# A change to a kernel

A Trainium2 kernel in Tile. Each change is traced through the code before it is run; then its result is given, and at the end why.

## The reference

~~~python
import numpy as np
import jax
import jax.numpy as jnp
def _softmax(x, axis=-1):
    return jax.nn.softmax(x, axis=axis)
def _gelu(x):
    return jax.nn.gelu(x, approximate=True)
def _silu(x):
    return jax.nn.silu(x)
def _sigmoid(x):
    return jax.nn.sigmoid(x)
def _layernorm(x, axis=-1, eps=1e-05):
    m = jnp.mean(x, axis=axis, keepdims=True)
    v = jnp.var(x, axis=axis, keepdims=True)
    return (x - m) / jnp.sqrt(v + eps)
def _scatter_add(tgt, idx, src, axis=0):
    return tgt.at[idx].add(src)
def _segment_sum(src, seg, n):
    return jax.ops.segment_sum(src, seg, n)
kernel_name = 'mk_gnn_resnorm_d1_gnn_r8_b32963'
def setup_inputs(seed: int=0):
    np.random.seed(seed)
    _w = jnp.asarray
    def _rec_inputs():
        import jax
        import jax.numpy as jnp
        _gk = jax.random.key(seed)
        x = -0.000202 + 1 * jax.random.normal(jax.random.fold_in(_gk, 1), (6250, 128), jnp.float32)
        src = jax.random.randint(jax.random.fold_in(_gk, 2), (100000,), 0, 6250, jnp.int32)
        dst = jax.random.randint(jax.random.fold_in(_gk, 3), (100000,), 0, 6250, jnp.int32)
        _o = jnp.argsort(dst, stable=True)
        src = src[_o]
        dst = dst[_o]
        edge_attr_4 = 0.000714719 + 1.00021 * jax.random.normal(jax.random.fold_in(_gk, 11), (100000, 4), jnp.float32)
        return (x, src, dst, edge_attr_4)
    x, src, dst, edge_attr_4 = _rec_inputs()
    def _L0_gnn_setup():
        import jax, jax.numpy as jnp
        import numpy as np
        N = 6250
        E = 100000
        H = 128
        ED = 4
        def layer_norm(x, g, b, eps=1e-05):
            mu = jnp.mean(x, axis=-1, keepdims=True)
            var = jnp.mean(jnp.square(x - mu), axis=-1, keepdims=True)
            return (x - mu) * jax.lax.rsqrt(var + eps) * g + b
        key = jax.random.key(seed)
        ks = jax.random.split(key, 12)
        def lin(k, fan_in, fan_out):
            bound = 1.0 / np.sqrt(fan_in)
            kw, kb = jax.random.split(k)
            W = jax.random.uniform(kw, (fan_in, fan_out), minval=-bound, maxval=bound, dtype=jnp.float32)
            b = jax.random.uniform(kb, (fan_out,), minval=-bound, maxval=bound, dtype=jnp.float32)
            return (W, b)
        node_features = jax.random.normal(ks[0], (N, H), dtype=jnp.float32)
        edge_index = jax.random.randint(ks[1], (2, E), 0, N, dtype=jnp.int32)
        edge_features = jax.random.normal(ks[2], (E, ED), dtype=jnp.float32)
        mW1, mb1 = lin(ks[3], 2 * H + ED, H)
        mW2, mb2 = lin(ks[4], H, H)
        uW1, ub1 = lin(ks[5], 2 * H, H)
        uW2, ub2 = lin(ks[6], H, H)
        ln_g = jnp.ones((H,), dtype=jnp.float32)
        ln_b = jnp.zeros((H,), dtype=jnp.float32)
        return {'node_features': node_features, 'edge_features': edge_features, 'mW1': mW1, 'mb1': mb1, 'mW2': mW2, 'mb2': mb2, 'uW1': uW1, 'ub1': ub1, 'uW2': uW2, 'ub2': ub2, 'ln_g': ln_g, 'ln_b': ln_b, 'edge_index': edge_index}
    _L0_gnn_all = _L0_gnn_setup()
    _L0_gnn_in = {k: v for k, v in _L0_gnn_all.items() if k in ('mW1', 'mb1', 'mW2', 'mb2', 'uW1', 'ub1', 'uW2', 'ub2', 'ln_g', 'ln_b')}
    del _L0_gnn_all
    return {'x': x, 'src': src, 'dst': dst, 'edge_attr_4': edge_attr_4, 'L0_gnn_mW1': _L0_gnn_in['mW1'], 'L0_gnn_mb1': _L0_gnn_in['mb1'], 'L0_gnn_mW2': _L0_gnn_in['mW2'], 'L0_gnn_mb2': _L0_gnn_in['mb2'], 'L0_gnn_uW1': _L0_gnn_in['uW1'], 'L0_gnn_ub1': _L0_gnn_in['ub1'], 'L0_gnn_uW2': _L0_gnn_in['uW2'], 'L0_gnn_ub2': _L0_gnn_in['ub2'], 'L0_gnn_ln_g': _L0_gnn_in['ln_g'], 'L0_gnn_ln_b': _L0_gnn_in['ln_b']}
def reference(x, src, dst, edge_attr_4, L0_gnn_mW1, L0_gnn_mb1, L0_gnn_mW2, L0_gnn_mb2, L0_gnn_uW1, L0_gnn_ub1, L0_gnn_uW2, L0_gnn_ub2, L0_gnn_ln_g, L0_gnn_ln_b):
    import jax
    import jax.numpy as jnp
    def _L0_gnn_ref(node_features, edge_features, mW1, mb1, mW2, mb2, uW1, ub1, uW2, ub2, ln_g, ln_b, edge_index):
        import jax, jax.numpy as jnp
        import numpy as np
        N = 6250
        E = 100000
        H = 128
        ED = 4
        def layer_norm(x, g, b, eps=1e-05):
            mu = jnp.mean(x, axis=-1, keepdims=True)
            var = jnp.mean(jnp.square(x - mu), axis=-1, keepdims=True)
            return (x - mu) * jax.lax.rsqrt(var + eps) * g + b
        src = edge_index[0]
        dst = edge_index[1]
        msg_in = jnp.concatenate([node_features[src], node_features[dst], edge_features], axis=1)
        h = jax.nn.silu(msg_in @ mW1 + mb1)
        messages = h @ mW2 + mb2
        aggregated = jax.ops.segment_sum(messages, dst, num_segments=N)
        upd_in = jnp.concatenate([node_features, aggregated], axis=1)
        u = jax.nn.silu(upd_in @ uW1 + ub1)
        updated = u @ uW2 + ub2
        return layer_norm(node_features + updated, ln_g, ln_b)
    edge_index = jnp.stack([src, dst])
    x = _layernorm(x + _L0_gnn_ref(x, edge_attr_4, L0_gnn_mW1, L0_gnn_mb1, L0_gnn_mW2, L0_gnn_mb2, L0_gnn_uW1, L0_gnn_ub1, L0_gnn_uW2, L0_gnn_ub2, L0_gnn_ln_g, L0_gnn_ln_b, edge_index), axis=-1)
    return x
~~~

## The kernel

This version passes the check below. Parts that the changes do not touch are left out, as marked.

~~~python
from contextlib import ExitStack
from bisect import bisect_right
from math import ceil, floor, prod, sqrt
import concourse.bass as bass
import concourse.tile as tile
from concourse import mybir
from concourse.masks import make_identity
from concourse._compat import with_exitstack
F32 = mybir.dt.float32
I32 = mybir.dt.int32
F16 = mybir.dt.float16
BF16 = mybir.dt.bfloat16
AF = mybir.ActivationFunctionType
OP = mybir.AluOpType
AX = mybir.AxisListType
ENG = mybir.EngineType
PSUM = bass.MemoryType.PSUM
DRAM = bass.MemoryType.DRAM
P = 128
EPS = 1e-5
IN_RANGE = "indices of nodes, which the reference takes to be in range"
@with_exitstack
def kernel_body(
    ctx: ExitStack,
    tc: tile.TileContext,
    x: bass.AP,
    src: bass.AP,
    dst: bass.AP,
    edge_attr: bass.AP,
    mW1: bass.AP,
    mb1: bass.AP,
    mW2: bass.AP,
    mb2: bass.AP,
    uW1: bass.AP,
    ub1: bass.AP,
    uW2: bass.AP,
    ub2: bass.AP,
    ln_g: bass.AP,
    ln_b: bass.AP,
    out: bass.AP,
):
    nc = tc.nc
    N, H = x.shape
    E, ED = edge_attr.shape
    assert H == P and mW1.shape[0] == 2 * H + ED
    NT = -(-N // P)
    NP = NT * P
    G = 8
    GE = G * P
    NG = -(-E // GE)
    assert NG <= P
    W = 80
    WS = 112
    NW = NP + W
    AW = 768
    K1 = W + ED
    RB = 14
# ... lines 58 to 64 stand in the diff
    NC = 10
    EC = E // NC
    EQ = 80
    EJ = EC // EQ
    TI = -(-E // P)
    SQ = 112
    SK = NG * G // SQ
    assert NG % RB == 0 and EC * NC == E and EJ * EQ == EC and SQ * SK == NG * G
    BN = 4
    batches = [(BN * k, BN) for k in range(NT // BN - 1)]
    rest_t = NT - BN * len(batches)
    batches += [(NT - rest_t, rest_t - 2), (NT - 2, 2)]
# ... lines 77 to 90 stand in the diff
        return listed.index(g)
    def stage_of(g):
        return next((j for j, l in enumerate(listed) if l >= g), len(listed))
    def x_stage(k):
        return stage_of(G * k - G - LEAD)
    def made_for(g):
        stage = stage_of(g - 4) - 1 if g in by_sort else turn_of(g) - LEAD
        return max(k for k in range(NB) if k < 2 or x_stage(k) + 2 < stage)
    def ahead(g, n):
        i = listed.index(g) + n
        return listed[i] if i < len(listed) else NG
    def window(b, half):
        def edge(node, sign):
            q = node * GE / N
            return q + sign * (sqrt(16 * max(q - q * q / GE, 0.0) + SLACK) + 1.5)
        lo = max(floor(edge(b * P, -1)), half * HB)
        hi = min(ceil(edge(min(b * P + P - 1, N - 1), 1)) + 1, half * HB + HB)
        return lo, hi
    consts = ctx.enter_context(tc.tile_pool(name="consts", bufs=1))
    dram = ctx.enter_context(tc.tile_pool(name="dram", bufs=1, space=DRAM))
    def groups(n, g):
        return [(i, min(g, n - i)) for i in range(0, n, g)]
    def tiles_of(g):
        return min(G, TI - g * G)
    def batch_of(g):
        return next(k for k in range(NB) if g <= last[k])
    def bcast(name, row):
        t = consts.tile([P, H], F32, name=name)
        nc.sync.dma_start(t, row.rearrange("(o f) -> o f", o=1).to_broadcast([P, H]))
        return t
    work_at, product_at = [0], [None]
    def counted(ins, to, share=1.0):
        work_at.append(work_at[-1] + share * max(P, prod(to.shape[1:])))
        product_at.append(ins)
    def matmul(to, *operands, share=1.0, **flags):
        counted(nc.tensor.matmul(to, *operands, **flags), to, share)
    def transpose(to, *operands):
        counted(nc.tensor.transpose(to, *operands), to)
    edges = ExitStack()
    edges.enter_context(tc.manual_schedule())
    kept = edges.enter_context(tc.tile_pool(name="kept", bufs=1))
    gath = edges.enter_context(tc.tile_pool(name="gath", bufs=AHEAD + 2))
    work = edges.enter_context(tc.tile_pool(name="edge", bufs=2))
    node = edges.enter_context(tc.tile_pool(name="node", bufs=2))
    ps = edges.enter_context(tc.tile_pool(name="edge_ps", bufs=2, space=PSUM))
    ps1 = edges.enter_context(tc.tile_pool(name="one_ps", bufs=1, space=PSUM))
    start = ExitStack()
    first = start.enter_context(tc.tile_pool(name="first", bufs=1, side="right"))
    def wide():
        return ps.tile([P, G, P], F32, name="pre")
    def narrow():
        return ps1.tile([P, 2 * P], F32, name="pt")
    def bank():
        return ps1.tile([P, BN, P], F32, name="pn")
    src_l = first.tile([SQ, SK, P], I32, name="src_l")
    nf_e = E // P
    nc.sync.dma_start(src_l[:, 0, :], src[: SQ * P].rearrange("(p c) -> p c", c=P))
    nf = N // P
    w1 = consts.tile([P, 2, H], F32, name="w1")
    xs, xT = {}, {}
    def load_x(eng, k, pool, **kw):
        i0, n = batches[k]
        xs[k] = pool.tile([P, BN, H], F32, **kw)
        if i0 + n > nf:
            nc.vector.memset(xs[k][:, nf - i0, :], 0.0)
            eng.dma_start(xs[k][: N - nf * P, nf - i0, :], x[nf * P :])
        n = min(n, nf - i0)
        eng.dma_start(
            xs[k][:, :n, :], x[i0 * P : (i0 + n) * P].rearrange("(i p) c -> p i c", p=P)
        )
    def load_first(k):
# ... lines 162 to 164 left out
        else:
            load_x(eng, k, first, name="xf", bufs=NX)
# ... lines 167 to 174 left out
    w_row_i = first.tile([P, W], I32, name="w_row_i")
    nc.gpsimd.iota(w_row_i, pattern=[[1, W]], base=0, channel_multiplier=0)
    p_row_i = first.tile([P, G], I32, name="p_row_i")
# ... lines 178 to 180 left out
    src_0 = first.tile([SQ, P], F32, name="src_0")
# ... lines 182 to 187 left out
    sd = dram.tile([4, QN * GE], F16, name="sd")
# ... lines 189 to 191 left out
    def fetch(g):
# ... lines 193 to 195 left out
        for i in range(tiles_of(g)):
            ins = nc.gpsimd.indirect_dma_start(
                out=rows[g][:, i, :],
                out_offset=None,
                in_=x if g < RAW else tab_a[:, :],
                in_offset=bass.IndirectOffsetOnAxis(ap=src_i[:, g, i : i + 1], axis=0),
            )
            if (g > RAW or g < RAW and G * g + i > 2) and i % 2 == 0:
                paced.append((ins, g, i))
    fetch(0)
    floor_i = first.tile([1, NG], I32, name="floor_i")
    ceil_i = first.tile([1, (NB + 1) * G], I32, name="ceil_i")
# ... lines 208 to 213 left out
    pos_i = first.tile([R, P], I32, name="pos_i")
    nc.gpsimd.iota(pos_i, pattern=[[P, P]], base=0, channel_multiplier=P * P)
    for g in range(1, RAW):
        fetch(g)
    b1 = bcast("b1", mb1)
    dst_l = first.tile([P, GE], I32, name="dst_l")
    full, rest = divmod(E, GE)
    low = full // 32 * 32
    if rest:
        nc.vector.memset(dst_l[low:NG], N)
    nc.sync.dma_start(dst_l[:low], dst[: low * GE].rearrange("(p j) -> p j", j=GE))
    for k in range(low, full):
# ... lines 226 to 234 left out
    A = kept.tile([P, NT, H], F32, name="A")
# ... lines 236 to 241 left out
    part_i = first.tile([P, 1], I32, name="part_i")
    nc.vector.tensor_scalar(part_i, p_row_i[:, 0:1], 2, None, op0=OP.logical_shift_right)
    part = consts.tile([P, 1], F32, name="part")
    nc.vector.tensor_scalar(part, part_i, -float(S0 // ED), None, op0=OP.add)
# ... lines 246 to 259 left out
        t, c = deg_at(g)
        return t[:, c : c + 1]
    rel = consts.tile([P, NG, G], F32, name="rel")
    base_p = consts.tile([P, NG], F32, name="base_p")
    base_i = consts.tile([1, NG], I32, name="base_i")
    off_i = consts.tile([1, NG], I32, name="off_i")
    bad_i = consts.tile([1, 1], I32, name="bad_i")
    rel_s = consts.tile([P, QN, G], F32, name="rel_s")
    apart = first.tile([R, 1], F32, name="apart")
    def to_row(col, n):
        pt = narrow()
        transpose(pt[0:1, :n], col, ident[:n, :n])
        return pt[0:1, :n]
    parts = {}
    def halves():
        return bank().rearrange("p i f -> p (i f)"), selected()
    def lists_1():
        base_c = first.tile([NG, 1], F32, name="base_c")
        nc.vector.tensor_copy(base_c, dst_l[:, 0:1])
        rel_n = first.tile([P, GE], F32, name="rel_n")[:NG]
        nc.vector.tensor_scalar(rel_n, dst_l, base_c, None, op0=OP.subtract)
        parts.update(base_c=base_c, rel_n=rel_n)
        nc.vector.memset(floor_i[:, 0:1], 0)
        nc.vector.memset(floor_i[:, last[NB - 2] + 1 :], batches[NB - 1][0] * P)
        nc.vector.memset(ceil_i[:, 84 + G // 2 :], batches[NB - 1][0] * P - W)
        nc.vector.memset(ceil_i[:, 92 + G // 2 :], NP)
        for g in range(NG):
            k = made_for(g)
            usual = (g + G // 2) // G
            if k < usual and g >= G:
                nc.vector.memset(
                    ceil_i[:, g + G // 2 : g + G // 2 + 1],
                    sum(n for _, n in batches[: k + 1]) * P - W,
                )
    def lists_2():
        n = G // 2
        to = rel.rearrange("c g i -> c i g")
        for h, pt in enumerate(halves()):
            for i in range(n):
                at = (h * n + i) * P
                transpose(
                    pt[:, i * NG : (i + 1) * NG], parts["rel_n"][:, at : at + P], ident[:NG, :NG]
                )
            nc.vector.tensor_copy(
                to[:, h * n : h * n + n, :], pt[:, : n * NG].rearrange("c (i g) -> c i g", g=NG)
            )
        base_f = first.tile([1, NG], F32, name="base_f")
        nc.vector.tensor_copy(base_f, to_row(parts["base_c"], NG))
        parts["base_f"] = base_f
    def lists_3():
        base_f = parts["base_f"]
        p_b = narrow()
        matmul(p_b[:, :NG], ones[0:1, :], base_f, start=True, stop=True)
        nc.vector.tensor_scalar(base_p, p_b[:, :NG], p_col, None, op0=OP.add)
        off = first.tile([1, NG], F32, name="off")
        nc.vector.tensor_copy(off, floor_i)
        nc.vector.tensor_sub(off, base_f, off)
        nc.vector.tensor_scalar(off_i, off, 0.0, float(AW - W), op0=OP.max, op1=OP.min)
        lim = first.tile([1, NG], F32, name="lim")
        nc.vector.tensor_copy(lim, ceil_i[:, G // 2 : G // 2 + NG])
        nc.vector.tensor_tensor(base_i, base_f, lim, op=OP.min)
        parts.update(off=off, lim=lim)
    def rest_of_sources():
        src_n = first.tile([SQ, SK, P], F32, name="src_n")
        nc.vector.tensor_copy(src_n[:, : SK - 1], src_l[:, 1:])
        k0 = 1
        for n, pt in zip((4, SK - 5), halves()):
            for k in range(n):
# ... lines 328 to 352 stand in the diff
    ea_l = {}
    def attributes(c):
        t = turn.tile([EQ, EJ * ED], F32, name="ea_l")
        chunk = edge_attr[c * EC : (c + 1) * EC]
        nc.sync.dma_start(t, chunk.rearrange("(q j) d -> q (j d)", q=EQ))
        ea_l[c] = t
    def attribute_rows(c):
        t = turn.tile([EQ, ED, EJ], F32, name="ea_t")
        nc.scalar.copy(t, ea_l.pop(c).rearrange("q (j d) -> q d j", d=ED))
        to = ea_d[:, c * EC : (c + 1) * EC]
        nc.scalar.dma_start(to.rearrange("d (q j) -> q d j", q=EQ), t)
    def destinations(g):
        near[g] = work.tile([P, GE], I32, name="near")[:W]
        n = min(GE, E - g * GE)
        if n < GE:
            nc.vector.memset(near[g][:, n:], N)
        nc.sync.dma_start(
            near[g][:, :n],
            dst[g * GE : g * GE + n].rearrange("(o e) -> o e", o=1).to_broadcast([W, n]),
        )
    def by_node(t):
        return t[:NP].rearrange("(i p) f -> p i f", p=P)
    def turned_x(k, pt, pool, **kw):
        n = batches[k][1]
        for i in range(n):
            transpose(pt[:, i, :], xs[k][:, i, :], ident)
        xT[k] = pool.tile([P, BN * P], F32, **kw)
        nc.scalar.copy(xT[k][:, : n * P], pt[:, :n, :].rearrange("p i f -> p (i f)"))
    def product(k, part, pm):
        n = batches[k][1]
        for i in range(n):
            matmul(
                pm[:, i, :], xT[k][:, i * P : (i + 1) * P], w1[:, part, :], start=True, stop=True
            )
    def make_b(k):
        i0, n = batches[k]
        pm = bank()
        product(k, 1, pm)
        tb = node.tile([P, BN, H], F32, name="o")
        nc.vector.tensor_add(tb[:, :n], pm[:, :n], b1[:, None, :].to_broadcast([P, n, H]))
        nc.sync.dma_start(by_node(tab_b)[:, i0 : i0 + n, :], tb[:, :n])
    def make_a(k, pm):
        i0, n = batches[k]
        product(k, 0, pm)
        nc.vector.tensor_copy(A[:, i0 : i0 + n], pm[:, :n])
        nc.sync.dma_start(by_node(tab_a)[:, i0 : i0 + n, :], A[:, i0 : i0 + n])
    def turned_first(k):
        pt = wide()
        if k < 2:
            turned_x(k, pt, node, name="xT", bufs=3)
        else:
            turned_x(k, pt, first, name="xT", bufs=2)
        return pt
    nc.vector.memset(src_l[:, SK - 1, :], 0)
    kf = (nf_e - SQ) // SQ
    nc.sync.dma_start(
        src_l[:, 1 : 1 + kf, :],
        src[SQ * P : (1 + kf) * SQ * P].rearrange("(k p c) -> p k c", p=SQ, c=P),
    )
    q0 = nf_e - (1 + kf) * SQ
    if q0:
        nc.sync.dma_start(
            src_l[:q0, SK - 1, :],
            src[(1 + kf) * SQ * P : nf_e * P].rearrange("(p c) -> p c", c=P),
        )
    if E % P:
        nc.sync.dma_start(
            src_l[q0 : q0 + 1, SK - 1, : E - nf_e * P],
# ... lines 421 to 428 left out
    def fill_ends():
        zeros = first.tile([W, H], F32, name="zeros")
        nc.vector.memset(zeros, 0.0)
        nc.sync.dma_start(tab_b[NP:NW], zeros)
        pad = first.tile([ED, NG * GE - E], F32, name="pad")
# ... lines 434 to 457 left out
    def merged():
        pt = narrow()
        transpose(pt[:, :H], w2, ident)
        w2t = first.tile([P, H], F32, name="w2t")
        nc.scalar.copy(w2t, pt[:, :H])
        pw = narrow()
        matmul(pw[:, :H], w2t, u1[:, 1, :], start=True, stop=True)
        nc.scalar.copy(wc, pw[:, :H])
        pb = narrow()
        matmul(pb[0:1, :H], mb2_col, u1[:, 1, :], start=True, stop=True)
        nc.scalar.copy(bc_row, pb[0:1, :H])
# ... lines 469 to 483 left out
    def load_bases(g):
        for to, of, eng, top in ((bases, base_i, ENG.SP, NP), (offs, off_i, ENG.DVE, AW - W)):
            _, vals = nc.values_load_multi_w_load_instructions(
# ... lines 487 to 494 left out
    def load(g):
# ... lines 496 to 500 left out
        nc.sync.dma_start(mv[turn_of(g) % NM][:W], tab_b[bass.ds(bases[g], W), :])
        nc.sync.dma_start(stbuf[turn_of(g) % NST][W:K1], ea_d[:, g * GE : (g + 1) * GE])
    oh, pre, xg, h_s = {}, {}, {}, {}
    def matrices(g):
# ... lines 505 to 507 left out
        nc.vector.tensor_scalar(
            stbuf[turn_of(g) % NST][:W],
# ... lines 510 to 513 left out
            op1=OP.add,
            accum_out=deg_col(g),
        )
        oh[g] = ohbuf[turn_of(g) % NST]
# ... lines 518 to 523 left out
    def turned_rows(g):
# ... lines 525 to 528 left out
        xg[g] = first.tile([P, G, P], F32, name="xg", bufs=2)
        nc.scalar.copy(xg[g], px)
    def before_rows(g):
        if g >= NG:
            return
        raw = g < RAW
        pre[g] = wide()
        st = stbuf[turn_of(g) % NST].rearrange("k (i c) -> k i c", i=G)
        for i in range(tiles_of(g)):
            matmul(
                pre[g][:, i, :], st[:, i, :], mv[turn_of(g) % NM], start=True, stop=not raw
# ... lines 540 to 545 left out
    def hidden(g):
# ... lines 547 to 549 left out
        h = hbuf[turn_of(g) % 2]
        p = pre.pop(g)
        if g < RAW:
# ... lines 553 to 558 left out
    def sums(g):
        n = tiles_of(g)
        h, o = h_s.pop(g) if g in h_s else hbuf[turn_of(g) % 2], oh.pop(g)
# ... lines 562 to 575 left out
    def open_batch(k):
# ... lines 577 to 579 left out
        if k:
            width = batches[k - 1][1] * P
            c0 = AW - width
            nc.scalar.copy(acc[k][:, :c0], acc[k - 1][:, width:])
            nc.scalar.copy(deg[k][:, :c0], deg[k - 1][:, width:])
        nc.scalar.copy(acc[k][:, c0:], zero.to_broadcast([P, AW - c0]))
        nc.scalar.copy(deg[k][:, c0:], zero[0:1].to_broadcast([1, AW - c0]))
# ... lines 587 to 595 left out
    def add(g, pt):
# ... lines 597 to 628 left out
        py = bank()
# ... lines 630 to 667 left out
    def node_z(k, r):
        n = batches[k][1]
        y, z = y_sb.pop(k), z_sb[k]
        for i in range(n):
            nc.vector.scalar_tensor_tensor(
                z[:, i, :], y[:, i, :], r[:, 0, i : i + 1], z[:, i, :], op0=OP.mult, op1=OP.add
# ... lines 674 to 704 left out
    def turned_lists():
        picked = first.tile([P, QN, G], F32, name="picked")
        nc.vector.tensor_copy(picked, src_i[:, Q0 : Q0 + QN * QD : QD, :])
        pt = narrow()
        transpose(pt[:R, :P], picked.rearrange("c q i -> c (q i)"), ident)
        again = first.tile([P, QN, G], F32, name="picked")
        nc.vector.tensor_copy(again, rel[:, Q0 : Q0 + QN * QD : QD, :])
        transpose(pt[:R, P:], again.rearrange("c q i -> c (q i)"), ident)
        return pt
    def sort_steps():
        src_q = first.tile([R, P], I32, name="src_q")
        rel_i = first.tile([R, P], I32, name="rel_i")
        sign = first.tile([R, 5], F32, name="sign")
        keys = first.tile([R, 2, P], F32, name="keys")
        rel_q = first.tile([R, P], F32, name="rel_back")
        natural = first.tile([R, P], F32, name="natural")
# ... lines 721 to 723 left out
        def make():
# ... lines 725 to 728 left out
            bit = first.tile([R, 3], I32, name="bit")
            for k in range(3):
                nc.vector.tensor_scalar(
                    bit[:, k : k + 1], p_row_i[:R, 0:1], k, 1,
                    op0=OP.logical_shift_right, op1=OP.bitwise_and,
                )
            nc.vector.tensor_scalar(sign[:, :3], bit, 2.0, -1.0, op0=OP.mult, op1=OP.add)
            nc.vector.tensor_tensor(sign[:, 3:], sign[:, 0:2], sign[:, 1:3], op=OP.mult)
            nc.vector.tensor_scalar(src_q, pt[:R, :P], float(GE), None, op0=OP.add)
            nc.vector.tensor_copy(rel_i, pt[:R, P:])
# ... lines 739 to 742 left out
                natural.bitcast(I32), src_q, 18, rel_i,
                op0=OP.logical_shift_left, op1=OP.bitwise_or,
            )
            nc.vector.tensor_copy(keys[:, 0], natural)
        at = [0]
        def stage(d, turn, last):
            of = keys[:, at[0]]
            at[0] = 1 - at[0]
            to = natural if last else keys[:, at[0]]
            for u, op in ((0, OP.min), (1, OP.max)):
                nc.vector.tensor_tensor(cut(to, d, u), cut(of, d, 0), cut(of, d, 1, turn), op=op)
        def signed(s):
            nc.vector.tensor_scalar(natural, natural, sign[:, s : s + 1], None, op0=OP.mult)
        def across(x, turn):
            other = rel_q
            nc.vector.stream_shuffle(other, natural, [p ^ x for p in range(32)])
            nc.vector.scalar_tensor_tensor(
                natural, other[:, ::-1] if turn else other, -1.0, natural, op0=OP.mult, op1=OP.max
            )
        def plain():
            nc.vector.tensor_scalar(keys[:, at[0]], natural, sign[:, 0:1], None, op0=OP.mult)
        todo = [make]
        for level in range(1, 11):
            if level > 7:
                x = (1 << (level - 7)) - 1
                plan = [(x, True, level - 8)] + [(1 << k, False, k) for k in range(level - 9, -1, -1)]
                s = None
                for x, turn, k in plan:
                    todo.append(lambda c=k if s is None else 3 + k: signed(c))
                    s = k
                    todo.append(lambda x=x, turn=turn: across(x, turn))
                todo.append(plain)
            top = min(level, 7) - 1
            for d in range(top, -1, -1):
                turn = level <= 7 and d == top and d > 0
                last = level >= 7 and d == 0
                todo.append(lambda d=d, turn=turn, last=last: stage(d, turn, last))
        def spread():
            k = natural.bitcast(I32)
            U = first.tile([R, 4, P], I32, name="fields")
            for f, (by, mask) in enumerate(((18, GE - 1), (10, P - 1), (7, G - 1), (0, P - 1))):
                nc.vector.tensor_scalar(
                    U[:, f, :], k, by, mask, op0=OP.logical_shift_right, op1=OP.bitwise_and
                )
            V = first.tile([R, 4, P], F16, name="fields16")
            nc.vector.tensor_copy(V, U)
            nc.sync.dma_start(sd.rearrange("f (p c) -> p f c", c=P), V)
            nc.vector.tensor_copy(rel_q, U[:, 3])
        def turned_back():
            pt = narrow()
            transpose(pt[:, :R], rel_q, ident[:R, :R])
            nc.vector.tensor_copy(rel_s.rearrange("c q i -> c (q i)"), pt[:, :R])
        def distance():
            node_i = first.tile([R, P], I32, name="node_i")
            nc.vector.tensor_scalar(
                node_i, natural.bitcast(I32), 18, None, op0=OP.logical_shift_right
            )
            q = keys[:, 0]
            nc.vector.tensor_scalar(
                q, node_i, -float(GE), GE / N, op0=OP.add, op1=OP.mult
            )
            d = natural
            nc.vector.scalar_tensor_tensor(
                d, pos_i, -1.0 / P, q, op0=OP.mult, op1=OP.add
            )
            nc.vector.tensor_mul(d, d, d)
            s = rel_i.bitcast(F32)
            nc.vector.tensor_scalar(s, q, 16.0 / GE, -16.0, op0=OP.mult, op1=OP.add)
# ... lines 811 to 817 stand in the diff
        t = {
            "O": lambda: pool.tile([P, G // 2, HB], BF16, name="O", bufs=3),
            "sc": lambda: pool.tile([P, 2, GE], F16, name="sc"),
            "ar": lambda: pool.tile([P, GE], F16, name="ar"),
            "h": lambda: pool.tile([P, G, H], F32, name="h_s"),
            "hT": lambda: pool.tile([P, HB], F32, name="hT", bufs=2),
        }
        t["Oc"] = pool.tile([P, GE], F32, name="Oc")
        t["st"] = pool.tile([P, GE], F32, name="st_s")
        t["mv"] = pool.tile([P, H], F32, name="mv_s")
        t["at"] = pool.tile([P, P], F32, name="at_s")
        nc.vector.memset(t["st"][S0 - 32 : S0], 0.0)
# ... lines 830 to 836 stand in the diff
    now = {}
# ... lines 838 to 855 stand in the diff
        need_bases(g)
        now["sc"] = t["sc"]()
        nc.sync.dma_start(
            now["sc"], sd[0:2, cols].rearrange("(o f) e -> o f e", o=1).to_broadcast([P, 2, GE])
        )
        now["ar"] = t["ar"]()
        nc.sync.dma_start(now["ar"][:W], sd[3:4, cols].to_broadcast([W, GE]))
        nc.sync.dma_start(now["ar"][S0:], sd[2:3, cols].to_broadcast([P - S0, GE]))
        nc.sync.dma_start(
            t["at"][:, S0:],
            edge_attr[g * GE : (g + 1) * GE].rearrange("(c a) d -> c (a d)", a=G),
        )
        nc.sync.dma_start(t["mv"][:W], tab_b[bass.ds(bases[g], W), :])
    def sorted_matrices(g):
        t = sel[0]
        nc.vector.tensor_scalar(
            t["st"][:W],
            now["ar"][:W],
            p_col[:W],
            0.0,
            op0=OP.is_equal,
            op1=OP.add,
            accum_out=deg_col(g),
        )
        nc.vector.tensor_scalar(t["Oc"], now["sc"][:, 1], p_col, None, op0=OP.is_equal)
    def picks(c):
        half, r0 = c // 2, c % 2 * (G // 2)
        O = sel[0]["O"]()
        key = now["sc"][:, 0, half * HB : (half + 1) * HB]
        for j in range(G // 2):
            r = r0 + j
            if j < 2:
                nc.vector.tensor_scalar(
                    O[:, j], key, p_rows[:, r : r + 1], None, op0=OP.is_equal
                )
            else:
                nc.scalar.activation(O[:, j], key, AF.Square, bias=p_less[:, r : r + 1])
        nc.scalar.activation(O[:, 2:], O[:, 2:], AF.Relu, bias=ones[:, 0:1], scale=-1.0)
        now[c] = O
    def selected():
        return ps1.tile([P, HB], F32, name="po")
    def attribute_part(half):
        t = sel[0]
        cols = slice(half * HB, (half + 1) * HB)
        px = bank().rearrange("p i f -> p (i f)")
        matmul(px, t["at"], t["Oc"][:, cols], start=True, stop=True)
        nc.vector.scalar_tensor_tensor(
            t["st"][S0:, cols], now["ar"][S0:, cols], part[S0:], px[S0:],
            op0=OP.is_equal, op1=OP.mult,
        )
    def begin_half(half):
        t = sel[0]
        now["po"] = selected()
        matmul(
            now["po"], t["mv"], t["st"][:, half * HB : (half + 1) * HB], start=True, stop=False
        )
    def select(c):
        half, r0 = c // 2, c % 2 * (G // 2)
        O, po = now.pop(c), now["po"]
        todo = []
        for b in range(NT):
            if r0 <= b % G < r0 + G // 2:
                lo, hi = window(b, half)
                if lo < hi:
                    todo.append((b, lo - half * HB, hi - half * HB))
        for i, (b, lo, hi) in enumerate(todo):
            for a in parts_of(b):
                last_one = c % 2 == 1 and i == len(todo) - 1 and a.tensor is sel[0]["low"].tensor
# ... lines 924 to 927 left out
    def sorted_hidden(half):
        now["hT", half] = sel[0]["hT"]()
        nc.scalar.activation(now["hT", half], now.pop("po"), AF.Silu)
    def turned_hidden(g, half):
        if half == 0:
            h_s[g] = sel[0]["h"]()
# ... lines 934 to 937 left out
        nc.scalar.copy(
# ... lines 939 to 956 left out
    def sorted_before(j):
        for k in by_sort:
            if stage_of(k) == j:
                add(k, sums(k))
# ... lines 961 to 965 left out
                begin_half(0)
                select(0)
                select(1)
                sorted_hidden(0)
            if d == 2:
                turned_hidden(k, 0)
                begin_half(1)
                select(2)
            if d == 1:
                select(3)
                sorted_hidden(1)
                sorted_oh(k)
    def sorted_behind(j):
        for k in by_sort:
            d = stage_of(k) - j
            if d == 4:
                attribute_part(1)
        for k in by_sort:
            d = stage_of(k) - j
            if d == 5:
                sorted_matrices(k)
            if d in (5, 4, 3, 2):
                picks(5 - d)
    def tables():
        steps = []
        def b_first(k):
            make_b(k)
            destinations(k)
        stages = [lists_1, lists_2, lists_3, rest_of_sources]
        stages += [lambda k=k: b_first(k) for k in range(2)]
        pt = {0: turned_first(0)}
        for k in range(NB):
            if k + 1 < NB:
                pt[k + 1] = turned_first(k + 1)
                if 2 + NX <= k + 1 + NX < NB:
                    load_first(k + 1 + NX)
            make_a(k, pt.pop(k)[:, BN:])
            for step in fills[2 * k : 2 * k + 2]:
                step()
            if k == 4:
                attributes(0)
            if k == 6:
                attribute_rows(0)
            if k >= LISTS and k - LISTS < len(stages):
                stages[k - LISTS]()
            elif k >= LISTS:
                if not steps:
                    steps, turned_back = sort_steps()
                for step in steps[:3]:
                    step()
                steps = steps[3:]
        return steps, turned_back
    todo, turned_back = tables()
    tables_end = work_at[-1]
    open_batch(0)
    for g in range(2):
        load(g)
        matrices(g)
    load(2)
    for g in range(2):
        turned_rows(g)
    before_rows(0)
    hidden(0)
    for j, g in enumerate(listed):
        begun[g] = work_at[-1]
        if g == 2:
            weights()
        if g == 5:
# ... lines 1034 to 1044 stand in the diff
                attributes(c)
            if j == at + 1:
                attribute_rows(c)
        sorted_ahead(j)
        sorted_first(j)
        if g + AHEAD >= RAW:
            fetch(ahead(g, AHEAD))
        if g + 2 < RAW:
# ... lines 1053 to 1058 stand in the diff
                step()
            todo = todo[n:]
        if g == last[NB - 2] + 1:
            node_y(NB - 2)
        before_rows(ahead(g, 1))
        if g == last[NB - 2] + 1:
            r = inverse(0, 2 * BN, NB - 2)
            node_z(NB - 2, r)
            node_o(NB - 3, r)
        hidden(ahead(g, 1))
        if g == NG - 1:
# ... lines 1070 to 1075 stand in the diff
        if g == last[NB - 2]:
            node_u(NB - 2)
    k = NB - 1
    n = batches[k][1]
    node_u(k)
    junk = node.tile([P, 1], F32, name="junk", bufs=1)
    nc.scalar.activation(junk, eps, AF.Sqrt)
    node_y(k)
    r = inverse(0, BN + batches[k - 1][1], k)
    node_z(k, r)
    node_o(k - 1, r)
    node_o(k, inverse(BN, BN + n))
# ... lines 1088 to 1095 stand in the diff
            k = bisect_right(turns, t) - 1
            share = (t - turns[k]) / (turns[k + 1] - turns[k])
            until = begun[knots[k]] + share * (begun[knots[k + 1]] - begun[knots[k]])
        tc.add_manual_dep(
            ins.ins,
            product_at[bisect_right(work_at, until) - 1].ins.name,
            mybir.DependencyInfo(mybir.DependencyClass.Sync, mybir.DependencyReason.DATA),
            reason="gathers go on with the products",
        )
    edges.close()
    ub2_b, g_b, b_b = late["ub2"], late["g"], late["b"]
    def update(pool, acc, deg, x_sb, xT):
        with ExitStack() as nodes:
            keep = nodes.enter_context(tc.tile_pool(name=f"keep{pool}", bufs=1))
            work = nodes.enter_context(tc.tile_pool(name=f"node{pool}", bufs=2))
            ps = nodes.enter_context(tc.tile_pool(name=f"node_ps{pool}", bufs=2, space=PSUM))
            y = keep.tile([P, NT, H], F32, name="y")
            mv = keep.tile([P, NT, 2], F32, name="mv")
            BG = 4
            def moments(dst_mv, v):
                st = work.tile([P, 6], F32, name="st")
                nc.vector.bn_stats(st, v)
                nc.vector.bn_aggr(dst_mv, st)
            for i0, n in groups(NT, BG):
                cols = slice(i0 * P, (i0 + n) * P)
                ps_a = ps.tile([P, BG * P], F32, name="ps_a")
                nc.tensor.matmul(ps_a[:, : n * P], w2, acc[:, cols], start=True, stop=False)
                nc.tensor.matmul(ps_a[:, : n * P], mb2_row, deg[:, cols], start=False, stop=True)
                aT = work.tile([P, BG * P], F32, name="aT")
                nc.vector.tensor_copy(aT[:, : n * P], ps_a[:, : n * P])
                ps_u = ps.tile([P, BG * P], F32, name="ps_u")
                nc.tensor.matmul(ps_u[:, : n * P], u1[:, 0, :], xT[:, cols], start=True, stop=False)
                nc.tensor.matmul(
                    ps_u[:, : n * P], u1[:, 1, :], aT[:, : n * P], start=False, stop=True
                )
                uT = work.tile([P, BG, P], F32, name="uT")
                nc.scalar.activation(
                    uT[:, :n].rearrange("p i f -> p (i f)"), ps_u[:, : n * P], AF.Silu, bias=ub1_col
                )
                ps_y = ps.tile([P, BG, H], F32, name="ps_y")
                for i in range(n):
                    nc.tensor.matmul(ps_y[:, i, :], uT[:, i, :], u2, start=True, stop=True)
                xu = work.tile([P, BG, H], F32, name="xu")
                nc.gpsimd.tensor_add(
                    xu[:, :n], x_sb[:, i0 : i0 + n, :], ub2_b[:, None, :].to_broadcast([P, n, H])
                )
                nc.vector.tensor_add(y[:, i0 : i0 + n, :], ps_y[:, :n], xu[:, :n])
                for i in range(n):
                    moments(mv[:, i0 + i, :], y[:, i0 + i, :])
            def inv_std(m, n):
                r = work.tile([P, 2, n], F32, name="r")
                nc.scalar.activation(r[:, 0, :], m[:, :, 1], AF.Sqrt, bias=eps)
                nc.vector.reciprocal(r[:, 0, :], r[:, 0, :])
                nc.vector.scalar_tensor_tensor(
                    r[:, 1, :], m[:, :, 0], -1.0, r[:, 0, :], op0=OP.mult, op1=OP.mult
                )
                return r
            def store(tile_, i0, n):
                m = min(i0 + n, nf) - i0
                if m > 0:
                    nc.sync.dma_start(
                        out[i0 * P : (i0 + m) * P].rearrange("(i p) f -> p i f", p=P),
                        tile_[:, :m],
                    )
                if i0 + n > nf:
                    nc.sync.dma_start(out[nf * P :], tile_[: N - nf * P, nf - i0, :])
            BO = 7
            for i0, n in groups(NT, BO):
# ... lines 1164 to 1195 left out
    with tc.If(bad > 0):
        with tc.tile_pool(name="all", bufs=1) as whole:
            x_sb = whole.tile([P, NT, H], F32, name="x_sb")
# ... lines 1199 to 1208 left out
            with tc.tile_pool(name="turned", bufs=2, space=PSUM) as turned:
                for i in range(NT):
# ... lines 1211 to 1214 left out
def general(tc, tab_a, tab_b, src_i, rel, base_p, ea_d, p_col, ident, mW1, acc, deg):
    nc = tc.nc
    NP, H = tab_a.shape
    _, NG, G = src_i.shape
    ED = ea_d.shape[0]
    GE = G * P
# ... lines 1221 to 1223 left out
    with ExitStack() as es:
# ... lines 1225 to 1237 left out
        nc.vector.tensor_scalar(spare, p_col, float(SPARE), None, op0=OP.add)
# ... lines 1239 to 1243 left out
        nc.vector.tensor_tensor(
            dst_f, rel, base_b[:, :, None].to_broadcast([P, NG, G]), op=OP.add
# ... lines 1246 to 1249 left out
        with tc.For_i(0, NG, 1) as g:
# ... lines 1251 to 1277 left out
            for i in range(G):
# ... lines 1279 to 1283 left out
                before = keep.tile([P, P], F32, name="before")
                nc.vector.tensor_mul(before, same, below)
                n_before = keep.tile([P, 1], F32, name="n_before")
                nc.vector.tensor_reduce(n_before, before, AX.X, OP.add)
# ... lines 1288 to 1298 left out
                nc.gpsimd.indirect_dma_start(
# ... lines 1300 to 1303 left out
                    compute_op=OP.add,
# ... lines 1305 to 1341 left out
~~~

## The check

Each version is built for the chip and then run in the instruction-level simulator with its race detector on. The run must end, and the outputs must be finite and agree with the reference within bounds. A version can fail by a data race, a semaphore race, a deadlock, NaN or inf, wrong values, a read of memory that it has not written, or a refusal by the build. The simulator fills memory that was never written with NaN and refuses most reads of bytes that still belong to an earlier tile. Tile gives a tile its slot at its first write; tiles of one tag take their slots in the order in which the code first writes them, while other ready work may be reordered; a deadlock over slots is found when the kernel is built.

## Change 1, to the kernel above

~~~diff
--- before.py
+++ after.py
@@ -58,7 +58,6 @@
     AHEAD = 4
     LEAD = 3
     PACE = 3.5
-    NEAR = 2.5
     RAW = 5
     NM = 4
     NST = 3
@@ -77,14 +76,15 @@
     NB = len(batches)
     last = [G * k + G for k in range(NB - 2)] + [NG - 4, NG - 1]
     assert rest_t == 5 and last[NB - 3] == NG - 10
-    Q0, QD, QN = 17, 5, 16
+    Q0, QD, QN = 15, 5, 16
     by_sort = {Q0 + QD * q: q for q in range(QN)}
     listed = [g for g in range(NG) if g not in by_sort]
     R = QN * G
-    SORTED = Q0 - 9
+    SORTED = Q0 - 7
     S0 = 96
     HB = GE // 2
     SLACK = 400.0
+    AC = NT // 4
     LISTS = 3
     assert R % 32 == 0 and W <= S0 and S0 + G * ED == P and listed[RAW] == RAW
     def turn_of(g):
@@ -328,25 +328,31 @@
                 transpose(pt[:, k * SQ : (k + 1) * SQ], src_n[:, k0 - 1 + k, :], ident[:SQ, :SQ])
             nc.vector.tensor_copy(src_s[:, k0 * SQ : (k0 + n) * SQ], pt[:, : n * SQ])
             k0 += n
-    def checks(rel_n, base_f, off, lim, apart):
-        far = first.tile([NG, 2], F32, name="far")
-        nc.vector.tensor_reduce(far[:, 0:1], rel_n, AX.X, OP.max)
-        nc.vector.tensor_reduce(far[:, 1:2], rel_n, AX.X, OP.min)
-        mid = (W - 1) / 2
+    mid = (W - 1) / 2
+    def check_1():
+        parts["far"] = first.tile([NG, 2], F32, name="far")
+        nc.vector.tensor_reduce(parts["far"][:, 0:1], parts["rel_n"], AX.X, OP.max)
+    def check_2():
+        far = parts["far"]
+        nc.vector.tensor_reduce(far[:, 1:2], parts["rel_n"], AX.X, OP.min)
         nc.vector.tensor_scalar(far, far, -mid, None, op0=OP.add)
         nc.vector.tensor_mul(far, far, far)
         nc.vector.tensor_reduce(far[:, 0:1], far, AX.X, OP.max)
-        worst = first.tile([1, 5], F32, name="worst")
-        nc.vector.tensor_reduce(worst[:, 4:5], to_row(apart, R), AX.X, OP.max)
-        nc.vector.tensor_scalar(worst[:, 4:5], worst[:, 4:5], -SLACK, None, op0=OP.add)
-        nc.vector.tensor_reduce(worst[:, 0:1], to_row(far[:, 0:1], NG), AX.X, OP.max)
-        nc.vector.tensor_scalar(worst[:, 0:1], worst[:, 0:1], -mid * mid, None, op0=OP.add)
+    def check_3():
+        off, lim = parts["off"], parts["lim"]
+        worst = parts["worst"] = first.tile([1, 5], F32, name="worst")
         nc.vector.tensor_reduce(worst[:, 1:2], off, AX.X, OP.min)
         nc.vector.tensor_scalar(worst[:, 1:2], worst[:, 1:2], -1.0, None, op0=OP.mult)
         nc.vector.tensor_reduce(worst[:, 2:3], off, AX.X, OP.max)
         nc.vector.tensor_scalar(worst[:, 2:3], worst[:, 2:3], float(W - AW), None, op0=OP.add)
-        nc.vector.tensor_sub(lim, base_f, lim)
+        nc.vector.tensor_sub(lim, parts["base_f"], lim)
         nc.vector.tensor_reduce(worst[:, 3:4], lim, AX.X, OP.max)
+    def check_4():
+        worst = parts["worst"]
+        nc.vector.tensor_reduce(worst[:, 4:5], to_row(apart, R), AX.X, OP.max)
+        nc.vector.tensor_scalar(worst[:, 4:5], worst[:, 4:5], -SLACK, None, op0=OP.add)
+        nc.vector.tensor_reduce(worst[:, 0:1], to_row(parts["far"][:, 0:1], NG), AX.X, OP.max)
+        nc.vector.tensor_scalar(worst[:, 0:1], worst[:, 0:1], -mid * mid, None, op0=OP.add)
         nc.vector.tensor_reduce(worst[:, 0:1], worst, AX.X, OP.max)
         nc.vector.tensor_scalar(bad_i, worst[:, 0:1], 0.0, None, op0=OP.is_gt)
     turn = edges.enter_context(tc.tile_pool(name="turn", bufs=1))
@@ -811,7 +817,7 @@
             nc.vector.tensor_mul(s, s, q)
             nc.vector.tensor_add(d, d, s)
             nc.vector.tensor_reduce(apart, d, AX.X, OP.max)
-        return todo + [spread, distance], turned_back
+        return todo + [spread, distance, check_1, check_2, check_3, check_4], turned_back
     sel = []
     def prepare():
         pool = edges.enter_context(tc.tile_pool(name="sel", bufs=1, side="right"))
@@ -830,7 +836,7 @@
         nc.vector.memset(t["mv"][S0 - 32 : S0], 0.0)
         nc.vector.memset(t["at"][:, :S0], 0.0)
         t["low"] = pool.tile([P, NT, H], BF16, name="A_low")
-        t["first"] = pool.tile([P, G + 1, 2, H], BF16, name="A_high")
+        t["first"] = pool.tile([P, AC + 1, 2, H], BF16, name="A_high")
         for i in range(G):
             nc.sync.dma_start(t["mv"][S0 + ED * i : S0 + ED * i + ED], mW1[2 * H :])
         sel.append(t)
@@ -838,18 +844,23 @@
     A_16 = A.rearrange("p i f -> p (i f)").bitcast(BF16).rearrange("p (i s f) -> p i s f", s=2, f=H)
     def parts_of(b):
         t = sel[0]
-        upper = t["first"][:, b] if b < G + 1 else A_16[:, b - G - 1]
+        upper = t["first"][:, b] if b < AC + 1 else A_16[:, b - AC - 1]
         return upper[:, 0], upper[:, 1], t["low"][:, b]
-    def split(c):
-        t = sel[0]
-        b0 = c * G + min(c, 1)
-        n = G + 1 if c == 0 else G
-        upper = t["first"] if c == 0 else A_16[:, b0 - G - 1 :]
-        a = A[:, b0 : b0 + n]
-        nc.scalar.copy(upper[:, :n, 0], a)
-        nc.vector.tensor_sub(a, a, upper[:, :n, 0])
-        nc.scalar.copy(upper[:, :n, 1], a)
-        nc.vector.tensor_sub(t["low"][:, b0 : b0 + n], a, upper[:, :n, 1])
+    def piece(c):
+        b0 = c * AC + min(c, 1)
+        n = AC if c else AC + 1
+        upper = sel[0]["first"] if c == 0 else A_16[:, b0 - AC - 1 : b0 - 1]
+        return A[:, b0 : b0 + n], upper, sel[0]["low"][:, b0 : b0 + n]
+    def split_high(c):
+        a, upper, _ = piece(c)
+        nc.scalar.copy(upper[:, :, 0], a)
+    def split_middle(c):
+        a, upper, _ = piece(c)
+        nc.vector.tensor_sub(a, a, upper[:, :, 0])
+        nc.scalar.copy(upper[:, :, 1], a)
+    def split_low(c):
+        a, upper, low = piece(c)
+        nc.vector.tensor_sub(low, a, upper[:, :, 1])
     def load_sorted(g):
         t, q = sel[0], by_sort[g]
         cols = slice(q * GE, (q + 1) * GE)
@@ -1034,11 +1045,11 @@
             merged()
         if g == SORTED:
             turned_back()
-            checks(parts["rel_n"], parts["base_f"], parts["off"], parts["lim"], apart)
             start.close()
             prepare()
-        if SORTED <= g < SORTED + 6:
-            split(g - SORTED)
+        pieces = [g - SORTED] if 0 <= g - SORTED < 4 else []
+        for c in pieces:
+            split_high(c)
         for c in range(1, NC):
             at = stage_of(max(1, c * EC // GE - 9))
             if j == at:
@@ -1053,6 +1064,8 @@
             turned_rows(g + 2)
         load(ahead(g, LEAD))
         matrices(ahead(g, 2))
+        for c in pieces:
+            split_middle(c)
         if g < SORTED:
             n = -(-len(todo) // (SORTED - g))
             for step in todo[:n]:
@@ -1070,6 +1083,8 @@
             with_b(NB - 1)
             node_x(NB - 1)
         sorted_before(j)
+        for c in pieces:
+            split_low(c)
         add(g, sums(g))
         sorted_behind(j)
         node_stage(j)
@@ -1088,8 +1103,7 @@
     knots = [g for g in listed if g <= Q0 + 1 or g - 1 in by_sort or g > max(by_sort)]
     turns = [turn_of(g) for g in knots]
     for ins, g, i in paced:
-        t = turn_of(g) + i / G
-        t -= (PACE if g < NG - 2 else PACE - 1) + NEAR * max(0.0, 1 - (t - RAW - 1) / (2 * RAW))
+        t = turn_of(g) + i / G - (PACE if g < NG - 2 else PACE - 1)
         if g < RAW:
             until = tables_end * (G * g + i - 2) / (RAW * G - 2)
         else:
~~~

### Trace

1. The diff, hunk by hunk.
- `NEAR` is removed.
- `Q0` goes from 17 to 15, so `by_sort` = {15, 20, …, 90}. `SORTED = Q0 - 7` = 8, as before (17 − 9). New `AC = NT // 4`.
- `checks` becomes `check_1..4`, with tiles `far` and `worst` in pool `first` and PSUM tag `pt` through `to_row`.
- The four checks are appended to the sort's `todo`.
- `t["first"]` grows from `G + 1` to `AC + 1` blocks in pool `sel`.
- `parts_of` uses `AC`. `split` becomes `piece`, `split_high`, `split_middle`, `split_low` on `A`, `A_16`, `A_high`, `A_low`.
- The `checks` call is removed; `split_high` runs for 4 pieces instead of `split` for 6.
- `split_middle` is placed after `matrices`.
- `split_low` is placed after `sorted_before(j)`.
- The pacing time `t` loses the `NEAR` term.

2. Sizes. N = 6250 gives NT = 49, NG = 98, AC = 12. `batches` has 11 of 4 tiles, then (44, 3) and (47, 2), NB = 13. `last` = 8, 16, …, 88, 94, 97. No new member of `by_sort` equals a `last` value; the old set held 32 and 72. The old maximum was 92, the new one is 90. `listed[RAW] == RAW` holds. `src_i[:, Q0 : Q0 + QN * QD : QD, :]` is 15:95:5, 16 groups, inside 98.

3. Coverage of the pieces. c = 0: b0 = 0, n = 13, into `first`. c = 1: b0 = 13, n = 12, upper `A_16[:, 0:12]`. c = 2: b0 = 25, upper `A_16[:, 12:24]`. c = 3: b0 = 37, tiles 37..48, upper `A_16[:, 24:36]`. That is 13 + 36 = 49 tiles. `parts_of(13)` gives `A_16[:, 0]`, `parts_of(48)` gives `A_16[:, 35]`; both match. Shapes of `a`, `upper[:, :, 0]` and `low` agree at n tiles.

4. Does a piece overwrite `A` that is still needed? Block i of `A_16` is 256 bf16, the 512 bytes of tile i. Piece 1 writes tiles 0..11, last read by `split_low(0)` one trip earlier. Piece 2 writes tiles 12..23 and reads 25..36; piece 1 (13..24) finished the trip before. Piece 3 writes 24..35 and reads 37..48. Source and destination are disjoint in every trip, and all accesses are on the one tile `A`, whose readers and writers Tile orders by its access history.

5. Are the splits traced before the first `select`? For g ≤ 14, j = g. `stage_of(15)` = 15, since `listed[15]` = 16. In `sorted_before`, `select(2)` is at `d == 2` and `select(3)` at `d == 1`. The condition over `begin_half(0)`, `select(0)`, `select(1)` is left out. The printed lines bound it: `picks(5 - d)` makes `now[1]` at d = 4 in `sorted_behind`, which follows `sorted_before`, so `select(1)` needs d ≤ 3, and `turned_hidden(k, 0)` at d = 2 needs it earlier. So d = 3, j = 12. The last `split_low(3)` is at g = 11. Old spacing: last split at 13, first select at 14. Every part is written first.

6. Is `sel[0]` there in time? `sorted_matrices(15)` and `picks(0)` run at d = 5, j = 10. They read `now["sc"]` from `load_sorted`, whose caller is left out (`sorted_ahead`). `SORTED` moved from Q0 − 9 to Q0 − 7, so `prepare()` runs at d = 7, before `sorted_ahead(8)` in the same trip. `made_for` uses `stage_of(g - 4) - 1`: for g = 20, `stage_of(16)` = 15, stage 14, against `stage_of(20)` = 19, so d = 5. For g = 15 it gives stage 10, d = 5. A load at d ≤ 7 finds `sel[0]`; the printed lines show nothing earlier. `rel_s` comes from `turned_back()` at g = 8, and `sd` from `spread`, traced before g = 8.

7. Table `tab_b` for the shifted groups. `lists_1` sets `ceil_i` from `made_for(g)`, which is computed from `by_sort` and `listed`, so limits follow the new set. `x_stage(2)` = `stage_of(5)` = 5, and 5 + 2 < 10, so `made_for(15)` ≥ 2; `x_stage(3)` = 13 fails, giving 2. `usual` = 19 // 8 = 2. Group 15 starts near node 15·1024/16 = 960, against a limit of 12·128 − 80 = 1456. A base above the limit would set `bad_i` through `worst[:, 3:4]` and take the general path, not a wrong read.

8. Do the checks run, and in a sound order? In `tables`, stages fill k = 3..8; k = 9..12 run 3 sort steps each, 12 in all, far short of the end of the list. The remainder runs with `n = -(-len(todo) // (SORTED - g))`; at g = 7 n is the whole rest. So the four checks are traced after `distance` writes `apart` and before `start.close()` at g = 8. `parts` was filled by `lists_1..3`. `check_1` writes `far[:, 0:1]`, `check_2` writes `far[:, 1:2]` before reading all of `far`. `check_3` writes `worst[1:4]`, `check_4` writes 4 and 0 before the full reduce. `lim` is overwritten after `base_i` read it in `lists_3`. No unwritten column is read.

9. Slot hazard on `pt` (bufs 1). Each `to_row` tile in `check_4` is written by its transpose and read by the very next VectorE reduce. The todo steps sit before `add(g, sums(g))`, so no `pt` from `sums` is open there. `make` reads a `pt` from `turned_lists`, as step one, long consumed. No cycle shows.

10. Neighbours of the split instructions. `split_middle` has VectorE wait on ScalarE's `split_high`, and `split_low` waits on the second copy; each waits only on instructions traced earlier. Dtypes and engines match the removed `split`; both SBUF inputs start at partition 0.

11. Space. `A_high` grows by 4 × 2 × 128 × 2 = 2048 bytes per partition. Several pools are left out, so the total cannot be formed. A refusal for space is possible but not shown.

12. Pacing. Each paced gather gets a Sync edge to `product_at[bisect_right(work_at, until) - 1]`. Could that product be traced after the gather, or `t` fall below `turns[0]` = 0? The smallest paced g above RAW is 6: t = 6 − 3.5 = 2.5. For turn T, t ≤ T + 0.75 − 3.5 = T − 2.75, while `fetch(ahead(g, AHEAD))` is traced at T − 4. The product is therefore traced later than the gather, in trip T − 3, or up to about T − 2 by interpolation. The rows are consumed at `hidden(ahead(g, 1))`, trip T − 1, after that product. For T ≥ 16 the removed term was already zero. For T = 6..15 each trip is a knot (`g <= Q0 + 1`), so `until` lies inside trip T − 4 or T − 3. GpSimd holds the gathers in order with rising `until`. A cycle needs TensorE work before `until` to depend on that gather: TensorE reads those rows' results only at `sums`, trip T. For T = 6, 7 (only g > RAW uses this), of trips 2 to 4 only trip 2 holds a `turned_rows`, of raw group 4, fetched earlier on the queue. No cycle forms. The index k + 1 stays in range: the last t is 81.5 − 2.5 = 79 at most, below turn 81.

13. Weighing. No printed line yields a fault. The riskiest new access is `select(0)` reading `A_low` and `A_16[:, 24:36]` at j = 12, closed by `pieces = [g - SORTED] if 0 <= g - SORTED < 4 else []`, which ends the splits at g = 11. What stays open is 2 KiB more in `sel` and the unseen timing of `load_sorted`. The forecast is a pass.

Verdict before the run: it passes the check (chance of passing: 77 in 100).

### Result

The version passed the check. It also gave the right result on a Trainium2 chip.

## Why change 1 passed

A near version produced NaN or inf:

~~~text
NonfiniteError: A_265 has 90 nan elements, 0.06866455078125%
~~~

From that version to this one:

~~~diff
--- before.py
+++ after.py
@@ -85,5 +85,5 @@
     HB = GE // 2
     SLACK = 400.0
-    SPLIT = ((0, 1), (1, 3), (3, 5), (5, 6))
+    AC = NT // 4
     LISTS = 3
     assert R % 32 == 0 and W <= S0 and S0 + G * ED == P and listed[RAW] == RAW
@@ -837,5 +837,5 @@
         nc.vector.memset(t["at"][:, :S0], 0.0)
         t["low"] = pool.tile([P, NT, H], BF16, name="A_low")
-        t["first"] = pool.tile([P, G + 1, 2, H], BF16, name="A_high")
+        t["first"] = pool.tile([P, AC + 1, 2, H], BF16, name="A_high")
         for i in range(G):
             nc.sync.dma_start(t["mv"][S0 + ED * i : S0 + ED * i + ED], mW1[2 * H :])
@@ -845,10 +845,10 @@
     def parts_of(b):
         t = sel[0]
-        upper = t["first"][:, b] if b < G + 1 else A_16[:, b - G - 1]
+        upper = t["first"][:, b] if b < AC + 1 else A_16[:, b - AC - 1]
         return upper[:, 0], upper[:, 1], t["low"][:, b]
     def piece(c):
-        b0 = c * G + min(c, 1)
-        n = G if c else G + 1
-        upper = sel[0]["first"] if c == 0 else A_16[:, b0 - G - 1 : b0 - 1]
+        b0 = c * AC + min(c, 1)
+        n = AC if c else AC + 1
+        upper = sel[0]["first"] if c == 0 else A_16[:, b0 - AC - 1 : b0 - 1]
         return A[:, b0 : b0 + n], upper, sel[0]["low"][:, b0 : b0 + n]
     def split_high(c):
@@ -1048,5 +1048,5 @@
             start.close()
             prepare()
-        pieces = range(*SPLIT[g - SORTED]) if 0 <= g - SORTED < len(SPLIT) else ()
+        pieces = [g - SORTED] if 0 <= g - SORTED < 4 else []
         for c in pieces:
             split_high(c)
~~~

The easiest place to break is the in-place split of `A`. `upper = A_16[:, b0 - AC - 1 : b0 - 1]` puts a piece's bf16 parts into the bytes of the n tiles that start n + 1 below `b0`, almost all the previous piece's source. The rule comes from the code: `split_low(c - 1)` must be traced before `split_high(c)`. The line `pieces = [g - SORTED] if 0 <= g - SORTED < 4 else []` keeps it, with one piece a trip: 13 + 3·12 = 49 tiles in trips 8 to 11. The old `split` kept it by finishing each piece in one call.

The near version's `SPLIT` puts pieces 1 and 2 in one trip, with `G` = 8. `split_high(2)` writes tiles 8..15 while `split_middle(1)` has yet to read tiles 9..16. That subtraction then writes fp32 over piece 2's high part in tiles 9..15, and `split_middle(2)` reads those bits as bf16, where some mantissa halves are NaN patterns. Tile follows this traced order, so no race appears.

The message fits: 90 / 0.06866455078125% = 131072 = 128·8·128, one piece of `A`. It names no instruction; piece 2's subtraction is the likely one. That version on a chip: not run.

The trace in hindsight. Step 4 decided it: one piece a trip, source and destination disjoint.

False:
- Step 2, "No new member of `by_sort` equals a `last` value": 40 and 80 are in both.
- Step 12, "t ≤ … T − 2.75": for groups 96 and 97 it reaches T − 1.75 and T − 2.
- Step 12, "in trip T − 3": t = T − 3.5 lies in trip T − 4.
- Step 13, "`select(0)` reading … `A_16[:, 24:36]`": those blocks hold tiles 37..48, whose `window` is empty in half 0 (tile 37 starts at position 716, past `HB` = 512). `select(0)` goes no higher than tile 27; `select(2)`, at j = 13, is the first select to read them.

Resting on left-out lines: step 5 (d = 3), step 6 (`load_sorted`), step 7 (1456: k = `usual`, so that memset is skipped), step 9 (`pt` in `make` and `sums`), step 12 (readers of the rows).

The result settles the 2048 bytes in `sel`, the timing of `load_sorted` and the pacing cycle.

To carry over. When an in-place conversion that reuses the previous piece's bytes is cut into phases traced at different places in a loop, list for each trip which tiles every phase writes and reads, and check that a piece's last phase is traced before the next piece's first write.
